# A change to a kernel

A Trainium2 kernel in raw Bass. Each change is traced through the code before it is run; then its result is given, and at the end why.

## The inputs

From the reference program:

~~~python
kernel_name = 'mk_perceiver_d1_seqx_r2_de0d68'
~~~

The reference program's inputs, by name, type and shape:

~~~text
x: float32 [8, 128, 512]
ctx_1024: float32 [8, 2048, 512]
L0_xattn_Wq: float32 [512, 512]
L0_xattn_bq: float32 [512]
L0_xattn_Wk: float32 [512, 512]
L0_xattn_bk: float32 [512]
L0_xattn_Wv: float32 [512, 512]
L0_xattn_bv: float32 [512]
L0_xattn_Wo: float32 [512, 512]
L0_xattn_bo: float32 [512]
L0_attn_w_in: float32 [512, 2048]
L0_attn_b_in: float32 [2048]
L0_attn_w_conv: float32 [4, 1024]
L0_attn_b_conv: float32 [1024]
L0_attn_w_x: float32 [1024, 96]
L0_attn_w_dt: float32 [64, 1024]
L0_attn_A_log: float32 [1024, 16]
L0_attn_D: float32 [1024]
L0_attn_w_out: float32 [1024, 512]
L0_ffn_dw_kernel: float32 [512, 1, 3]
L0_ffn_dw_bias: float32 [512]
L0_ffn_pw_w: float32 [512, 512]
L0_ffn_pw_b: float32 [512]
L0_ffn_router_w: float32 [8, 512]
L0_ffn_router_b: float32 [8]
L0_ffn_expert_w: float32 [8, 512, 512]
L0_ffn_expert_b: float32 [8, 512]
L0_ffn_out_w: float32 [512, 512]
L0_ffn_out_b: float32 [512]
L0_ffn_norm_w: float32 [512]
L0_ffn_ff_down_w: float32 [128, 512]
L0_ffn_ff_down_b: float32 [128]
L0_ffn_ff_up_w: float32 [512, 128]
L0_ffn_ff_up_b: float32 [512]
~~~

## The kernel

This version passes the check below. Parts that the changes do not touch are left out, as marked.

~~~python
from contextlib import ExitStack
from dataclasses import dataclass
import concourse.bass as bass
from concourse import mybir
F32 = mybir.dt.float32
F32R = mybir.dt.float32r
U32 = mybir.dt.uint32
ALU = mybir.AluOpType
ACT = mybir.ActivationFunctionType
AX = mybir.AxisListType
P = 128
BANK = 512
B, L, D = 8, 128, 512
KC = D // P
T = B * L
SKV = 2048
H, DH = 16, 32
HG = P // DH
CH = SKV // BANK
# ... lines 20 to 26 left out
    def sb(self, name, shape, dt=F32):
        return self.ctx.enter_context(self.nc.sbuf_tensor(f"{self.prefix}_{name}", shape, dt))
# ... lines 29 to 33 left out
class Mixing:
    SIGNALS = ("o_made", "added", "chain", "var_ready", "root_ready", "scaled", "normed", "turned", "hi_out", "lo_out",
               "biased", "wi_hi_out", "wi_lo_out", "a_stored")
    ORDER = (2, 0, 1, 3)
    xres: object
    wo: object
    wo_t: object
    bo: object
    w_in: object
    xn_hi: object
    xn_lo: object
    o_made: object
    added: object
    chain: object
    var_ready: object
    root_ready: object
    scaled: object
    normed: object
    turned: object
    hi_out: object
    lo_out: object
    biased: object
# ... lines 56 to 61 stand in the diff
    eng.bn_stats(stats, x).then_inc(chain, 1)
    eng.wait_ge(chain, base + 1)
    eng.bn_aggr(mv, stats).then_inc(chain, 1)
    eng.wait_ge(chain, base + 2)
    eng.tensor_scalar(rstd, mv[:, 1:2], EPS, None, ALU.add).then_inc(var_ready, 1)
# ... lines 67 to 70 left out
def queries(nc, x, wq_t, bq, ident_dram, ident, xt, to_split, q_scratch, q_stored):
    with ExitStack() as ctx:
        st = Stage(nc, ctx, "q")
        xn = st.sb("xn", [P, 2, D])
        xn_hi, xn_lo = st.sb("xn_hi", [P, KC, T], F32R), st.sb("xn_lo", [P, KC, T], F32R)
# ... lines 76 to 85 left out
        (w_in, chain, var_ready, root_ready, scaled, normed, turned, hi_out, lo_out, split_hi, wq_lo_out, q_made,
         q_out) = st.sems("w_in", "chain", "var_ready", "root_ready", "scaled", "normed", "turned", "hi_out", "lo_out",
# ... lines 88 to 112 left out
        def _(act):
# ... lines 114 to 128 left out
            def round_turned(b):
                act.wait_ge(turned, b + 1)
                nc.scalar.copy(xn_hi[:, :, b * L:(b + 1) * L], turned_tile(b)).then_inc(hi_out, 1)
# ... lines 132 to 152 left out
        def _(dve):
# ... lines 154 to 167 left out
            def rest_of_turned(b):
                dve.wait_ge(hi_out, b + 1)
                dve.tensor_tensor(xn_lo[:, :, b * L:(b + 1) * L], turned_tile(b),
                                  xn_hi[:, :, b * L:(b + 1) * L].bitcast(F32), ALU.subtract).then_inc(lo_out, 1)
# ... lines 172 to 188 left out
        def _(pe):
# ... lines 190 to 195 left out
            def first_rests():
# ... lines 197 to 199 left out
                pe.wait_ge(lo_out, B // 2)
# ... lines 201 to 203 left out
            def project(n):
                g, m = n // KC, n % KC
                if n >= 4:
                    pe.wait_ge(q_out, n - 3)
                cols = slice(m * P, (m + 1) * P)
                for k in range(KC):
                    x_hi, x_lo = (part[:, k, g * BANK:(g + 1) * BANK] for part in (xn_hi, xn_lo))
                    pe.matmul(qp[:, n % 4, :], wq_hi[:, k, cols], x_hi, start=(k == 0), stop=False)
                    pe.matmul(qp[:, n % 4, :], wq_lo[:, k, cols], x_hi, start=False, stop=False)
                    mm = pe.matmul(qp[:, n % 4, :], wq_hi[:, k, cols], x_lo, start=False, stop=(k == KC - 1))
                mm.then_inc(q_made, 1)
            def turn(b):
                pe.wait_ge(normed, b + 1)
                if b >= 2:
                    pe.wait_ge(lo_out, b - 1)
# ... lines 219 to 229 left out
            for n in range(1, KC):
                turn(B // 2 + n)
                project(n)
            pe.wait_ge(lo_out, B)
            for n in range(KC, 2 * KC):
                project(n)
def attention(nc, ctx_t, w_hi, w_lo, c_hi, c_lo, bk, bv, ident, q_scratch, q_stored, kv_scratch, a_scratch, mix):
    with ExitStack() as ctx:
        st = Stage(nc, ctx, "a")
        wk_hi, wk_lo, wv_hi, wv_lo = w_hi[:, 0], w_lo[:, 0], w_hi[:, 1], w_lo[:, 1]
        xres, wo, xn_hi, xn_lo, ln = mix.xres, mix.wo, mix.xn_hi, mix.xn_lo, mix
# ... lines 241 to 245 left out
        q_stack = st.sb("q_stack", [P, H, L])
        top, top_late = st.sb("top", [P, L]), st.sb("top_late", [P, L])
        neg_max = st.sb("neg_max", [P, 1])
        neg_rows = st.sb("neg_rows", [P, L])
        shift = st.sb("shift", [P, SKV])
        pt = st.sb("pt", [P, HG, CH, BANK])
        half = st.sb("half", [P, 2, BANK])
# ... lines 253 to 258 stand in the diff
        xn = k_new
        at = v_new[:].rearrange("p s (k l) -> p s k l", k=KC)
        ones = st.sb("ones", [P, L])
        bias_k = st.sb("bias_k", [P, KC])
        bias_v = st.sb("bias_v", [P, D])
        inv_t = st.sb("inv_t", [P, L])
        s_ps = st.ps("s", [P, CH, BANK])
# ... lines 266 to 271 stand in the diff
            "top_turned", "negated", "spread", "rows_out", "shifted", "exped", "halved", "quartered",
            "paired", "parted", "weighed", "totaled", "inv_out", "out_ready")
        raw_in = st.sems(*[f"raw_in{k}" for k in range(KC)])
        k_stored = st.sems("k_stored0", "k_stored1")
# ... lines 276 to 281 left out
        AHEAD = 2
        GROUPS = H // HG
        quarter = lambda r: slice(DH * r, DH * r + DH)
        cols_of = lambda c: slice(c * BANK, (c + 1) * BANK)
# ... lines 286 to 288 left out
        LAST = H * (B - 1)
        half_no = lambda h, s: LAST + 2 * h + s
        HALF = CH // 2
        in_half = lambda s: slice(s * HALF * BANK, (s + 1) * HALF * BANK)
        place_of = lambda s: s_ps[:, HALF * s:HALF * s + HALF, :]
        EARLY = B - 1
        batch_at = lambda h, lag: (h - lag) // 2 if h >= lag and (h - lag) % 2 == 0 and (h - lag) // 2 < EARLY else None
        heads_and_after = range(1, 2 * EARLY + 7)
# ... lines 297 to 300 left out
        def _(sp):
# ... lines 302 to 309 left out
            def load_stack(b, h):
                for r in range(CH):
                    sp.dma_start(stack[quarter(r), h % RING, :],
                                 kv_scratch[b, 0, h // HG, quarter(h % HG), cols_of(r)]).then_inc(stack_in[h % RING], 16)
            def load_values(b, g):
                sp.dma_start(v[:, g % 2].rearrange("p j n -> p (j n)"), kv_scratch[b, 1, g]).then_inc(v_in[g % 2], 16)
            def store_keys(b, c, p):
                sp.wait_ge(k_out, H * b + HG * c + p + 1)
                sp.dma_start(kv_scratch[b, 0, p, :, cols_of(c)], k_new[:, p % 2]).then_inc(k_stored[p % 2], 16)
            def store_values(b, c, p):
                sp.wait_ge(v_out, H * b + HG * c + p + 1)
                sp.dma_start(kv_scratch[b, 1, :, :, (KV * c + p) * P:(KV * c + p + 1) * P].rearrange("g p n -> p g n"),
                             v_new[:, p % 2].rearrange("p (g n) -> p g n", n=P)).then_inc(v_stored[p % 2], 16)
            def refill_raw(b, c, k):
                sp.wait_ge(clo_out, KC * (CH * b + c - AHEAD) + k + 1)
# ... lines 325 to 340 left out
            def slot(b, g, p, projects, final):
                h = HG * g + p
                if h < H - RING:
                    sp.wait_ge(scored, H * b + h + 1 if projects or h == 0 else half_no(h, 1))
                    sp.wait_ge(k_stored[(g + 1) % 2], 16 * 2 * CH * (b + 1))
                    load_stack(b, h + RING)
                if p == 1:
                    if g >= 2:
                        sp.wait_ge(weighed, CH * (GROUPS * b + g - 1))
# ... lines 350 to 352 left out
                if projects:
                    if p == HG - 1:
                        sp.wait_ge(scored, H * b + h + 1)
                        load_queries(b + 1, g)
                    store_keys(b + 1, g, p)
                    if h >= H - RING:
                        sp.wait_ge(scored, H * b + h + 1)
# ... lines 360 to 364 left out
            def store_out(b, g):
                sp.wait_ge(out_ready, GROUPS * b + g + 1)
                sp.dma_start(a_scratch[b, :, g, :], out_t[:, g % 2, :]).then_inc(ln.a_stored, 16)
            def heads(b, first, projects, final):
                for g in range(GROUPS):
                    for p in range(HG):
# ... lines 371 to 373 left out
                        elif p == HG - 1 and not first:
                            store_out(b - 1, GROUPS - 1)
# ... lines 376 to 379 left out
            def load_mixer_weights(n):
                for k in range(KC):
                    if n:
                        sp.wait_ge(ln.wi_lo_out, KC * (n - 1) + k + 1)
                    else:
                        sp.wait_ge(clo_out, KC * (CH * (B - 1) + CH - 1 - AHEAD) + k + 1)
                    sp.dma_start(raw[:, k], mix.w_in[:, k, mix.quarter(n)]).then_inc(raw_in[k], 16)
            def load_outputs(j):
                if j >= 2:
                    sp.wait_ge(ln.o_made, j - 1)
                sp.wait_ge(ln.a_stored, 16 * GROUPS * (j + 1))
                sp.dma_start(at[:, j % 2], a_scratch[j]).then_inc(at_in[j % 2], 16)
            sp.dma_start(wo[:], mix.wo_t).then_inc(small_in, 16)
            sp.dma_start(bo_all[:], mix.bo.partition_broadcast(P)).then_inc(small_in, 16)
# ... lines 394 to 397 left out
            for g in range(GROUPS):
                for p in range(HG):
                    h = HG * g + p
                    slot(B - 1, g, p, False, True)
                    if p == HG - 1:
                        store_out(*((B - 1, g - 1) if g >= 1 else (B - 2, GROUPS - 1)))
                    if h == 4:
# ... lines 405 to 411 stand in the diff
            def split_rest(b, c, k):
                pool.wait_ge(chi_out, KC * (CH * b + c - AHEAD) + k + 1)
                s = (c + CH) % 2
                nc.gpsimd.tensor_tensor(c_lo[:, s, k], raw[:, k], c_hi[:, s, k].bitcast(F32),
                                        ALU.subtract).then_inc(clo_out, 1)
            def halve_weights(b, g, p, fresh):
                n, w = H * b + HG * g + p, pt_head(g, p)
# ... lines 419 to 422 left out
            def add_weights(b, g, p, fresh):
                n = H * b + HG * g + p
# ... lines 425 to 429 left out
                if not (fresh and g <= 1):
                    pool.wait_ge(totaled, GROUPS * b + g - 1)
# ... lines 432 to 434 left out
            for c in range(AHEAD, CH):
# ... lines 436 to 439 left out
            def heads(b, fresh, projects, final):
                for g in range(GROUPS):
# ... lines 442 to 450 left out
            def split_mixer_rest(n, k):
                pool.wait_ge(ln.wi_hi_out, KC * n + k + 1)
                nc.gpsimd.tensor_tensor(w_lo[:, n, k], raw[:, k], w_hi[:, n, k].bitcast(F32), ALU.subtract)\
                    .then_inc(ln.wi_lo_out, 1)
            def add_output_bias(j):
                nc.gpsimd.tensor_tensor(xres[:, j, :], xres[:, j, :], bo_all[:], ALU.add).then_inc(ln.biased, 1)
            def rest_of_turned(j):
                pool.wait_ge(ln.hi_out, hi_no(j))
                nc.gpsimd.tensor_tensor(xn_lo[:, j], turned_rows, xn_hi[:, j].bitcast(F32), ALU.subtract)\
                    .then_inc(ln.lo_out, 1)
# ... lines 461 to 473 left out
        def _(act):
            act.wait_ge(small_in, 32)
            def split_head(b, c, k):
                act.wait_ge(projected, 2 * CH * (CH * b + c - 1))
                act.wait_ge(raw_in[k], 16 * (CH * b + c - AHEAD + 1))
                nc.scalar.copy(c_hi[:, (c + CH) % 2, k], raw[:, k]).then_inc(chi_out, 1)
            def bias_keys(b, c, p, src, fresh=False):
                if not (fresh and c == 0 and p < 2):
                    act.wait_ge(k_stored[p % 2], 16 * (2 * CH * b + 2 * c + p // 2))
                act.wait_ge(projected, 2 * H * b + tile_no(c, p, 0) + 1)
                nc.scalar.activation(k_new[:, p % 2], src, ACT.Identity, bias=bias_k[:, p:p + 1]).then_inc(k_out, 1)
            def exponentials(b, g, p, fresh, halves=False):
                act.wait_ge(shifted, half_no(HG * g + p, 1) if halves else H * b + HG * g + p + 1)
                if not (fresh and g == 0):
                    act.wait_ge(weighed, CH * (GROUPS * b + g - 1) + p + 1)
                    act.wait_ge(halved, HG * (GROUPS * b + g))
                nc.scalar.activation(pt_head(g, p), shift[:].rearrange("p (i n) -> p i n", n=BANK), ACT.Exp).then_inc(exped, 1)
            def copy_last_negative(h):
                act.wait_ge(spread, LAST + h + 1)
                act.wait_ge(shifted, half_no(h - 1, 1))
                nc.scalar.copy(neg_rows[:], m_ps[:, 2 * L:3 * L]).then_inc(rows_out, 1)
            def copy_negative(n, fresh=False):
                act.wait_ge(spread, n + 1)
                if not fresh:
                    act.wait_ge(shifted, n)
# ... lines 499 to 520 left out
            def round_mixer_weights(n, k):
                act.wait_ge(projected, 2 * H * B)
                act.wait_ge(raw_in[k], 16 * (CH * B - AHEAD + n + 1))
                nc.scalar.copy(w_hi[:, n, k], raw[:, k]).then_inc(ln.wi_hi_out, 1)
# ... lines 525 to 535 left out
            def round_turned(j):
                act.wait_ge(ln.turned, j + 1)
                rows = p_ps[:, 1].rearrange("p (k l) -> p k l", k=KC)
                if j < BY_POOL:
                    if j:
                        act.wait_ge(ln.lo_out, j)
                    else:
                        act.wait_ge(v_out, H * B)
                    nc.scalar.copy(turned_rows, rows).then_inc(ln.hi_out, 1)
                nc.scalar.copy(xn_hi[:, j], rows).then_inc(ln.hi_out, 1)
# ... lines 546 to 564 left out
        def _(dve):
            dve.wait_ge(small_in, 32)
            def bias_values(b, c, p, src, fresh=False):
                if not (fresh and c == 0 and p < 2):
                    dve.wait_ge(v_stored[p % 2], 16 * (2 * CH * b + 2 * c + p // 2))
                dve.wait_ge(projected, 2 * H * b + tile_no(c, p, 1) + 1)
# ... lines 571 to 577 left out
            def negative_top(n, fresh=False):
                dve.wait_ge(top_turned, n + 1)
                if not fresh:
                    dve.wait_ge(spread, n)
                dve.tensor_reduce(neg_max[:], m_ps[:, :L], AX.X, ALU.max, negate=True).then_inc(negated, 1)
            def shift_scores(n, fresh=False):
# ... lines 584 to 586 left out
                dve.tensor_tensor(shift[:].rearrange("p (k q) -> p k q", q=L),
                                  s_ps[:].rearrange("p i n -> p (i n)").rearrange("p (k q) -> p k q", q=L),
                                  neg_rows[:].unsqueeze(1).to_broadcast([P, SKV // P, L]), ALU.add).then_inc(shifted, 1)
            def top_of_half(h, s):
                dve.wait_ge(scored, half_no(h, s))
                dve.wait_ge(top_turned, half_no(h - 1, s) if h >= 2 else LAST + 1)
                dve.tensor_reduce((top_late if s else top)[:], place_of(s).rearrange("p i n -> p (i n)")
                                  .rearrange("p (k q) -> p q k", q=L), AX.X, ALU.max).then_inc(blocked, 1)
            def negative_of_halves(h):
                dve.wait_ge(top_turned, half_no(h, 1))
                dve.wait_ge(spread, LAST + h)
# ... lines 598 to 635 left out
            def add_output(j):
                dve.wait_ge(ln.o_made, j + 1)
                dve.wait_ge(ln.biased, j + 1)
                dve.tensor_tensor(xres[:, j, :], xres[:, j, :], p_ps[:, 0], ALU.add).then_inc(ln.added, 1)
            def statistics(j):
                dve.wait_ge(ln.added, j + 1)
# ... lines 642 to 653 left out
            def rest_of_turned(j):
                dve.wait_ge(ln.hi_out, hi_no(j))
                dve.tensor_tensor(xn_lo[:, j], p_ps[:, 1].rearrange("p (k l) -> p k l", k=KC),
                                  xn_hi[:, j].bitcast(F32), ALU.subtract).then_inc(ln.lo_out, 1)
# ... lines 658 to 682 left out
        def _(pe):
            def three(out, w_hi, w_lo, x_hi, x_lo, first, final):
                pe.matmul(out, w_hi, x_hi, start=first, stop=False)
                pe.matmul(out, w_lo, x_hi, start=False, stop=False)
                return pe.matmul(out, w_hi, x_lo, start=False, stop=final)
            def split_done(b, c):
                pe.wait_ge(clo_out, KC * (CH * b + c - AHEAD + 1))
# ... lines 690 to 713 left out
            def scores(b, h):
                pe.wait_ge(stack_in[h % RING], 64 * (H // RING * b + h // RING + 1))
# ... lines 716 to 721 left out
            def half_scores(h, s):
                pe.wait_ge(stack_in[h % RING], 64 * (H // RING * (B - 1) + h // RING + 1))
                pe.wait_ge(q_in[h // HG], 64 * B)
                pe.wait_ge(shifted, half_no(h - 1, s) if h >= 2 else LAST + 1)
# ... lines 726 to 731 left out
            def turn_half(h, s):
                pe.wait_ge(blocked, half_no(h, s))
                pe.wait_ge(negated, LAST + h)
                pe.transpose(m_ps[:, s * L:(s + 1) * L], (top_late if s else top)[:], ident[:]).then_inc(top_turned, 1)
            def spread_negative(n, at, fresh=False):
# ... lines 737 to 739 left out
                pe.transpose(m_ps[:, at * L:(at + 1) * L], neg_max[:].to_broadcast([P, L]), ident[:]).then_inc(spread, 1)
# ... lines 741 to 745 left out
            def weigh(b, g, i, fresh):
                if i == 0:
                    pe.wait_ge(exped, HG * (GROUPS * b + g + 1))
                    pe.wait_ge(v_in[g % 2], 16 * (GROUPS // 2 * b + g // 2 + 1))
                    if not (fresh and g == 0):
                        pe.wait_ge(out_ready, GROUPS * b + g)
# ... lines 752 to 757 left out
            def total(b, g):
                pe.wait_ge(parted, HG * (GROUPS * b + g + 1))
# ... lines 760 to 765 left out
            pe.wait_ge(k_out, H)
            pe.wait_ge(v_out, H)
# ... lines 768 to 777 left out
            def slot(b, g, p, first):
                h = HG * g + p
                n = H * b + h + 1
                pe.wait_ge(shifted, n)
# ... lines 782 to 788 left out
                pe.wait_ge(k_out, H * (b + 1) + HG * g + p)
# ... lines 790 to 794 left out
                pe.wait_ge(v_out, H * (b + 1) + HG * g + p)
                values(b + 1, g, p, p_ps[:, 1])
            def heads(b, first):
                for g in range(GROUPS):
                    for p in range(HG):
                        slot(b, g, p, first)
# ... lines 801 to 803 left out
            def project_output(h, lag, ks):
                j = batch_at(h, lag)
                if j is not None:
                    if ks[0] == 0:
                        pe.wait_ge(small_in, 64)
                        pe.wait_ge(at_in[j % 2], 16 * (j // 2 + 1))
                        if j >= 1:
                            pe.wait_ge(ln.added, j)
                        else:
                            pe.wait_ge(k_out, H * B)
                    for k in ks:
                        mm = pe.matmul(p_ps[:, 0], at[:, j % 2, k], wo[:, k, :], start=(k == 0), stop=(k == KC - 1))
                    if ks[-1] == KC - 1:
                        mm.then_inc(ln.o_made, 1)
            def turn_normalised(h):
                j = batch_at(h, 7)
                if j is not None:
# ... lines 821 to 823 left out
                    elif j:
                        pe.wait_ge(ln.lo_out, j)
                    else:
                        pe.wait_ge(v_out, H * B)
# ... lines 828 to 833 stand in the diff
                    half_scores(h, s)
                turn_normalised(h)
                turn_half(h, 0)
                project_output(h, 2, (0,))
                project_output(h, 3, (2,))
                turn_half(h, 1)
                project_output(h, 2, (1,))
# ... lines 841 to 846 stand in the diff
                    turn_normalised(H + 1)
# ... lines 848 to 853 stand in the diff
XD = DTR + 2 * N
G, BG = 2, B // 2
def mixer_in(nc, a_scratch, mix, wi_hi, wi_lo, b_in, w_conv, b_conv, w_x, ident, to_load, bc_scratch, rows, u, gate, xd):
    with ExitStack() as ctx:
# ... lines 858 to 864 stand in the diff
        wc = st.sb("wc", [P, DT, TW])
        bc = st.sb("bc", [P, DT])
        wx = st.sb("wx", [P, DT, XD])
        xn = st.sb("xn", [P, D])
# ... lines 869 to 874 left out
        tp = tp_ps[:]
        ip = st.ps("ip", [P, 4, BANK])
        (w_in_s, i_made, i_out, taps, conv_done, u_done, padded, xd_made, xd_out, a_in) = st.sems(
            "w_in", "i_made", "i_out", "taps", "conv_done", "u_done", "padded", "xd_made", "xd_out", "a_in")
# ... lines 879 to 891 stand in the diff
                sp.dma_start(wi_raw[:, s], mix.w_in[:, :, mix.quarter(2 + s)]).then_inc(wi_in[s], 16)
            sp.wait_ge(xd_out, G)
            sp.dma_start(bc_scratch, xd[DTR:XD, :]).then_inc(a_in, 16)
# ... lines 895 to 901 stand in the diff
                nc.gpsimd.tensor_tensor(wi_lo[:, s], wi_raw[:, s], wi_hi[:, s].bitcast(F32), ALU.subtract)\
                    .then_inc(ln.wi_lo_out, 1)
        @block.scalar
# ... lines 905 to 944 stand in the diff
                    make_u(c - 1)
                if n == number[DT + KC, G - 1]:
                    make_u(DT - 1)
        @block.vector
        def _(dve):
            dve.wait_ge(ln.o_made, J + 1)
            dve.wait_ge(ln.biased, J + 1)
            dve.tensor_tensor(xres[:, J, :], xres[:, J, :], op[:, 0, :], ALU.add).then_inc(ln.added, 1)
            dve.wait_ge(ln.added, J + 1)
            dve.bn_stats(stats[:], xres[:, J, :]).then_inc(ln.chain, 1)
            dve.wait_ge(ln.chain, 3 * J + 1)
            dve.bn_aggr(mv[:], stats[:]).then_inc(ln.chain, 1)
            dve.wait_ge(ln.chain, 3 * J + 2)
            dve.tensor_scalar(rstd[:], mv[:, 1:2], EPS, None, ALU.add).then_inc(ln.var_ready, 1)
            dve.wait_ge(ln.root_ready, J + 1)
            dve.reciprocal(rstd[:], rstd[:]).then_inc(ln.chain, 1)
            dve.wait_ge(ln.chain, 3 * J + 3)
            dve.tensor_scalar(shift_by[:], mv[:, 0:1], rstd[:], -1.0, ALU.mult, ALU.mult).then_inc(ln.scaled, 1)
            dve.wait_ge(ln.hi_out, J + 1 + 5)
            dve.tensor_tensor(xn_lo[:, J], tp.rearrange("p (k l) -> p k l", k=KC), xn_hi[:, J].bitcast(F32),
                              ALU.subtract).then_inc(ln.lo_out, 1)
            dve.wait_ge(w_in_s, 96)
            for c in range(DT):
                dve.wait_ge(i_out, number[c, G - 1] + 1)
# ... lines 969 to 978 left out
            for g in range(G):
# ... lines 980 to 982 left out
        def _(pe):
            def x_dbl():
                pe.wait_ge(w_in_s, 96)
                pe.wait_ge(u_done, DT)
                for g in range(G):
                    for c in range(DT):
                        mm = pe.matmul(op[0:XD, g, :], wx[:, c, :], u[:, c, g * BANK:(g + 1) * BANK],
                                       start=(c == 0), stop=(c == DT - 1))
                    mm.then_inc(xd_made, 1)
            def project(n):
# ... lines 993 to 1022 stand in the diff
def mixer_scan(nc, wd, a_neg, dsk, ident, bc_scratch, w_out, rows, places, u, gate, xd):
    with ExitStack() as ctx:
        st = Stage(nc, ctx, "s")
        PAIRS = N // 2
        TILES = G * DT
        b_row = rows
        c_row = nc.alloc_sbuf_tensor_at("s_c_row", [P, N, BANK], F32, offset=places[0])
        diag = nc.alloc_sbuf_tensor_at("s_diag", [P, PAIRS, BG, L], F32, offset=places[1])
        du, du_t, even_seen, odd_seen = (
            nc.alloc_sbuf_tensor_at(f"s_{name}", shape, F32, offset=places[1] + (4 * n + 16) * 1024)
            for n, (name, shape) in enumerate((("du", [P, 2, BANK]), ("du_t", [P, 2, BG, P]), ("even_seen", [P, 2, BANK]),
# ... lines 1034 to 1059 left out
        EARLY = 2
# ... lines 1061 to 1120 left out
        def _(act):
# ... lines 1122 to 1142 left out
            def make_diagonal(k, g):
                if g:
                    act.wait_ge(odd_driven, PAIRS * (DT - 1) + k + 1)
                for b in range(BG):
                    nc.scalar.activation(diag[:, k, b], ident[:], ACT.Copy,
                                         scale=b_turned[:, BG * g + b, 2 * k + 1:2 * k + 2]).then_inc(diag_out, 1)
# ... lines 1149 to 1182 left out
        def _(dve):
# ... lines 1184 to 1231 left out
            def finish(t):
                d = t % DT
                dve.wait_ge(summed, odd_sum_no(PAIRS * (t + 1) - 1))
                dve.scalar_tensor_tensor(out=y_ps[:, t % 2, :], in0=u[:, d, cols_of(t)], scalar=dsk[:, d:d + 1],
                                         in1=y_ps[:, t % 2, :], op0=ALU.mult, op1=ALU.add).then_inc(skipped, 1)
# ... lines 1237 to 1311 left out
E = 8
HID = D // 4
K3 = 3
def experts(nc, w, ident, iota, rows, x_hi, x_lo, ew_hi, ew_lo, pw, xres, u, u_place, r_scratch, out):
    with ExitStack() as ctx:
        st = Stage(nc, ctx, "e")
# ... lines 1318 to 1349 left out
        index = st.sb("index", [P, B, E], U32)
# ... lines 1351 to 1419 left out
        def _(pool):
            nc.gpsimd.memset(xf_t[:, :, :, 0:K3 - 1], 0.0).then_inc(padded, 1)
            nc.gpsimd.memset(ones[:], 1.0).then_inc(padded, 1)
            def rest_of_expert(e, half):
                ks = slice(2 * half, 2 * half + 2)
# ... lines 1425 to 1452 left out
        def _(act):
# ... lines 1454 to 1518 left out
            def silu_expert(e, n):
                i = NT * e + n
                act.wait_ge(made, expert_no(i))
# ... lines 1522 to 1529 left out
            for e in range(E):
                for n in range(NT):
# ... lines 1532 to 1534 left out
                    if n == 1 and e == E - 1:
                        act.wait_ge(ow_in, 16)
                        act.wait_ge(made, expert_no(NT * (E - 1) - 1))
# ... lines 1538 to 1544 left out
            for g in range(G):
                act.wait_ge(fd_made, g + 1)
                nc.scalar.activation(ff_t[:, group(g)], ps[:, g, :], ACT.Gelu, bias=fdb[:, 0:1]).then_inc(astep, 1)
        @block.vector
        def _(dve):
# ... lines 1550 to 1558 left out
            def statistics(b):
                dve.wait_ge(made, b + 1)
# ... lines 1561 to 1578 left out
            for b in range(B):
# ... lines 1580 to 1584 left out
                if b == 4:
                    dve.wait_ge(padded, PAD)
# ... lines 1587 to 1600 left out
            for g in range(G):
                dve.wait_ge(made, B + NT + g + 1)
# ... lines 1603 to 1608 left out
            for b in range(B):
                dve.wait_ge(lg_out, SCORES_OUT + b + 2)
                dve.max_index(index[:, b, :], top[:, b, :], logits[:, b, :]).then_inc(lg_out, 1)
            dve.wait_ge(lg_out, SCORES_OUT + 2 * B + 1)
            dve.tensor_copy(chosen[:], index[:]).then_inc(dstep, 1)
# ... lines 1614 to 1631 left out
            dve.wait_ge(padded, CLEARED)
# ... lines 1633 to 1652 left out
            def root_of_squares(g):
                dve.wait_ge(ss_made, g + 1)
                dve.tensor_scalar(rms[:, g], ps[:, 4 + g, 0:BG], 1.0 / D, RMS_EPS, ALU.mult, ALU.add).then_inc(dstep, 1)
# ... lines 1656 to 1658 left out
                dve.tensor_tensor(diag[:, g], ident[:].unsqueeze(1).to_broadcast([P, BG, L]),
                                  rms[:, g].unsqueeze(2).to_broadcast([P, BG, L]), ALU.mult).then_inc(dstep, 1)
            def scale_group(g):
                dve.wait_ge(rows_made, g + 1)
                for n in range(KC * g, KC * g + KC):
                    k, cols = tile_of(n)
                    dve.scalar_tensor_tensor(out=h_t[:, k, cols], in0=x1_t[:, k, cols], scalar=nw[:, k:k + 1],
                                             in1=ps[:, 4 + g, :], op0=ALU.mult, op1=ALU.mult).then_inc(h_out, 1)
            def add_output(n):
                k, cols = tile_of(n)
                dve.wait_ge(made, output_no(n))
# ... lines 1670 to 1673 left out
            def add_rows(b):
                dve.wait_ge(turned, B + 2 + b + 1)
                dve.wait_ge(padded, BIASED)
                dve.tensor_tensor(xres[:, b, :], xres[:, b, :], tp[:, b % 2, :], ALU.add).then_inc(added, 1)
            def finish(b):
                dve.wait_ge(f_made, b + 1)
                dve.wait_ge(added, b + 1)
                dve.tensor_tensor(xres[:, b, :], xres[:, b, :], ps[:, 2 + b % 4, :], ALU.add).then_inc(fin_out, 1)
            for n in range(KC + 1):
                add_output(n)
            root_of_squares(0)
            add_output(KC + 1)
            scale_group(0)
# ... lines 1687 to 1701 stand in the diff
            def turn(b, src):
                for k in range(KC):
                    mm = pe.transpose(tp[:, b % 2, k * L:(k + 1) * L], src(k), ident[:])
                mm.then_inc(turned, 1)
# ... lines 1706 to 1710 left out
            def three(out, w_hi, w_lo, x_hi, x_lo, first, final):
                pe.matmul(out, w_hi, x_hi, start=first, stop=False)
                pe.matmul(out, w_hi, x_lo, start=False, stop=False)
                return pe.matmul(out, w_lo, x_hi, start=False, stop=final)
            WHOLE = 2
            for b in range(B):
# ... lines 1717 to 1722 left out
                for c in range(DT):
                    if b < WHOLE:
                        mm = pe.matmul(ps[:, b, :], u[:, c, batch(b)], rows[:, c, :], start=(c == 0), stop=(c == DT - 1))
                    else:
                        mm = three(ps[:, b % 4, :], u_hi[:, b % 2, c], u_lo[:, b % 2, c], wo_hi[:, c], wo_lo[:, c], c == 0,
                                   c == DT - 1)
                mm.then_inc(made, 1)
                if b >= 1:
                    turn_normalised(b - 1)
            def pointwise(n):
# ... lines 1733 to 1744 left out
                mm.then_inc(made, 1)
            def route_group(g):
# ... lines 1747 to 1749 left out
                mm.then_inc(made, 1)
# ... lines 1751 to 1756 left out
            def expert(e, n):
# ... lines 1758 to 1761 left out
                if e == 0 and n in (0, KC):
                    pe.wait_ge(lo_out, n + KC)
# ... lines 1764 to 1769 left out
                mm.then_inc(made, 1)
# ... lines 1771 to 1782 left out
            def output(n):
# ... lines 1784 to 1792 left out
                for i in range(KC):
                    rows_of = slice(k * P, (k + 1) * P)
                    mm = three(ps[:, n % 4, :], ow_hi[:, i, rows_of], ow_lo[:, i, rows_of], y_hi[:, i, cols], y_lo[:, i, cols],
                               i == 0, i == KC - 1)
                mm.then_inc(made, 1)
            def squares(n):
                k, g = n % KC, n // KC
                pe.wait_ge(hp_out, square_no(n))
                for b in range(BG):
                    mm = pe.matmul(ps[:, 4 + g, b:b + 1], h_t[:, k, batch(BG * g + b)], ones[:, 0:1],
                                   start=(k == 0 and b == 0), stop=(k == KC - 1 and b == BG - 1))
                if k == KC - 1:
                    mm.then_inc(ss_made, 1)
            def spread(g):
# ... lines 1807 to 1817 stand in the diff
                turn(b, lambda k: h_t[:, k, batch(b)])
            def up(b):
                if b % BG == 0:
                    pe.wait_ge(astep, gelu_no(b // BG))
                if b >= 4:
                    pe.wait_ge(fin_out, b - 3)
                pe.matmul(ps[:, 2 + b % 4, :], ff_t[:, batch(b)], fu[:], start=True, stop=True).then_inc(f_made, 1)
            for n in range(NT):
                output(n)
                if n >= 1:
# ... lines 1828 to 1844 stand in the diff
                up(b)
def layer(nc, a, out):
    q_scratch = nc.dram_tensor("q_scratch", (B, KC, P, L), F32, kind="Internal").ap()
    kv_scratch = nc.dram_tensor("kv_scratch", (B, 2, KC, P, SKV), F32, kind="Internal").ap()
    bc_scratch = nc.dram_tensor("bc_scratch", (2 * N, T), F32, kind="Internal").ap()
    a_scratch = nc.dram_tensor("a_scratch", (B, P, KC, L), F32, kind="Internal").ap()
    r_scratch = nc.dram_tensor("r_scratch", (B * E, L), F32, kind="Internal").ap()
    with ExitStack() as ctx:
        st = Stage(nc, ctx, "l")
# ... lines 1854 to 1858 left out
        x_hi, x_lo, w_hi, w_lo = pairs
        ident, xres, wo = st.sb("ident", [P, P]), st.sb("xres", [P, B, D]), st.sb("wo", [P, KC, D])
        by_batch = lambda x: x[:].rearrange("p s k n -> p (s k n)").rearrange("p (b k l) -> p b k l", k=KC, l=L)
        mix = Mixing(xres, wo, a["wo"], a["bo"], a["w_in"], by_batch(x_hi), by_batch(x_lo), *st.sems(*Mixing.SIGNALS))
        to_split = [(a["wk"], w_hi[:, 0], w_lo[:, 0]), (a["wv"], w_hi[:, 1], w_lo[:, 1])]
        to_split += [(a["ctx"][0, s], x_hi[:, s], x_lo[:, s]) for s in range(2)]
        q_stored, = st.sems("q_stored")
        queries(nc, a["x"], a["wq"], a["bq"], a["ident"], ident, xres, to_split, q_scratch, q_stored)
        attention(nc, a["ctx"], w_hi, w_lo, x_hi, x_lo, a["bk"], a["bv"], ident, q_scratch, q_stored, kv_scratch, a_scratch,
                  mix)
# ... lines 1869 to 1871 left out
        with ExitStack() as mixer:
            sm = Stage(nc, mixer, "l")
            wd, a_neg, dsk = sm.sb("wd", [P, DIN]), sm.sb("a_neg", [P, DT, N]), sm.sb("dsk", [P, DT])
            gate, xd = sm.sb("gate", [P, DT, T]), sm.sb("xd", [P, T])
# ... lines 1876 to 1923 left out
~~~

## The check

Each version is built for the chip and then run in the instruction-level simulator with its race detector on. The run must end, and the outputs must be finite and agree with the reference within bounds. A version can fail by a data race, a semaphore race, a deadlock, NaN or inf, wrong values, a read of memory that it has not written, or a refusal by the build. The simulator fills memory that was never written with NaN and refuses most reads of bytes that still belong to an earlier tile. The race detector takes semaphore waits and drains, with what follows from them, as order. Queue order serves between TensorE's matmuls and transposes, except in the row-tile case below; on another engine it does not order a compute instruction's write after an earlier compute instruction's read, whatever the distance. It also counts as data races, when nothing orders them, two engines on one PSUM bank and 32-partition quadrant, reads included; two matmuls from different row tiles of one tiling mode into one bank and quadrant; and two Pool instructions in which different Q7 cores both read or both write the same 16 partitions, the cores being counted from each operand's start partition. A wait on an engine's compute instruction covers its earlier compute instructions. Most reads of SBUF or PSUM bytes last written under another tensor's name are refused, padding included.

## Change 1, to the kernel above

~~~diff
--- before.py
+++ after.py
@@ -56,6 +56,8 @@
     wi_hi_out: object
     wi_lo_out: object
     a_stored: object
+    last: object = None
+    first: object = None
     def quarter(self, n):
         return slice(self.ORDER[n] * BANK, (self.ORDER[n] + 1) * BANK)
 def layer_norm_steps(eng, x, out, stats, mv, rstd, root_ready, var_ready, chain, done, b, base):
@@ -253,6 +255,7 @@
         fourth = st.sb("fourth", [P, BANK])
         part = st.sb("part", [P, 2, HG, L])
         out_t = st.sb("out_t", [P, 2, L])
+        mix.last = out_t[:, (H // HG - 1) % 2, :]
         bo_all = st.sb("bo", [P, D])
         stats, mv = st.sb("stats", [P, B, 6]), st.sb("mv", [P, B, 2])
         rstd, shift_by = st.sb("rstd", [P, B]), st.sb("shift_by", [P, B])
@@ -266,6 +269,7 @@
         o_ps = st.ps("o", [P, BANK])
         m_ps = st.ps("m", [P, BANK])
         p_ps = st.ps("pj", [P, 2, BANK])
+        mix.first = p_ps[:, 0], s_ps[:, CH - 1, :]
         (small_in, chi_out, clo_out, projected, k_out, v_out, ones_out, scored, blocked, top_turned, negated,
          spread, rows_out, shifted, exped, halved, quartered, paired, parted, weighed, totaled, inv_out, out_ready) = st.sems(
             "small_in", "chi_out", "clo_out", "projected", "k_out", "v_out", "ones_out", "scored", "blocked",
@@ -405,7 +409,6 @@
                         load_mixer_weights(1)
                     if h % 2 == 1 and 2 <= (h + 1) // 2 < EARLY:
                         load_outputs((h + 1) // 2)
-            store_out(B - 1, GROUPS - 1)
         @block.gpsimd
         def _(pool):
             nc.gpsimd.memset(ones[:], 1.0).then_inc(ones_out, 1)
@@ -828,6 +831,17 @@
                     for k in range(KC):
                         mm = pe.transpose(p_ps[:, 1, k * L:(k + 1) * L], xn[:, j % 2, k * P:(k + 1) * P], ident[:])
                     mm.then_inc(ln.turned, 1)
+            def project_mixer(tile, out):
+                if tile == 0:
+                    pe.wait_ge(ln.wi_lo_out, KC)
+                    pe.wait_ge(ln.lo_out, B // 2)
+                    pe.wait_ge(ln.added, EARLY)
+                else:
+                    pe.wait_ge(shifted, half_no(H - 1, 1))
+                cols = slice(tile * P, (tile + 1) * P)
+                for k in range(KC):
+                    three(out, w_hi[:, 0, k, cols], w_lo[:, 0, k, cols], xn_hi[:, 0:B // 2, k, :], xn_lo[:, 0:B // 2, k, :],
+                          k == 0, k == KC - 1)
             weigh_last(B - 1, 0, 0, False)
             for h in range(1, H):
                 for s in range(2):
@@ -841,6 +855,7 @@
                 project_output(h, 3, (3,))
                 spread_negative(LAST + h, 2)
                 weigh_last(B - 1, h // HG, h % HG, False)
+            project_mixer(0, p_ps[:, 0])
             for i in range(CH):
                 weigh(B - 1, GROUPS - 1, i, False)
                 if i == 1:
@@ -848,6 +863,7 @@
             for h in heads_and_after[H + 1:]:
                 turn_normalised(h)
             total(B - 1, GROUPS - 1)
+            project_mixer(1, s_ps[:, CH - 1, :])
 DIN = 2 * D
 DT = DIN // P
 N, DTR, TW = 16, 64, 4
@@ -858,7 +874,7 @@
         st = Stage(nc, ctx, "m")
         xres, wo, xn_hi, xn_lo, ln = mix.xres, mix.wo, mix.xn_hi, mix.xn_lo, mix
         J = B - 1
-        at = st.sb("at", [P, KC, L])
+        at = st.sb("at", [P, KC - 1, L])
         QUARTERS = 2 * DIN // BANK
         wi_raw = rows[:].rearrange("p (s k) n -> p s k n", s=2)
         bi = st.sb("bi", [P, 2 * DT])
@@ -879,13 +895,18 @@
         wi_in = st.sems("wi_in0", "wi_in1")
         block = ctx.enter_context(nc.Block())
         ORDER = [c for q in mix.ORDER for c in range(KC * q, KC * q + KC)]
-        tiles = [(c, g) for g in range(G) for c in ORDER[:KC]] + [(c, g) for c in ORDER[KC:] for g in range(G)]
+        AHEAD = 2
+        tiles = [(c, g) for g in range(G) for c in ORDER[:KC + AHEAD]] + [(c, g) for c in ORDER[KC + AHEAD:] for g in range(G)]
         number = {tile: n for n, tile in enumerate(tiles)}
+        bank_of = lambda n: (n + 3) % 4
+        DONE = 2
+        made_no = lambda n: n + 1 - DONE
+        quarter_end = lambda s: max(n for n, (c, g) in enumerate(tiles) if c // KC == mix.ORDER[s])
         @block.sync
         def _(sp):
             sp.dma_start(bi[:], b_in).then_inc(a_in, 16)
-            sp.wait_ge(ln.a_stored, 16 * KC * B)
-            sp.dma_start(at[:], a_scratch[J]).then_inc(a_in, 16)
+            sp.wait_ge(ln.a_stored, 16 * (KC * B - 1))
+            sp.dma_start(at[:], a_scratch[J, :, 0:KC - 1, :]).then_inc(a_in, 16)
             for dst, src in ((wc, w_conv), (bc, b_conv), (wx, w_x)) + to_load:
                 sp.dma_start(dst[:], src).then_inc(w_in_s, 16)
             for s in range(2):
@@ -895,7 +916,8 @@
             sp.wait_ge(a_in, 48)
         @block.gpsimd
         def _(pool):
-            pool.wait_ge(ln.a_stored, 16 * KC * B)
+            pool.wait_ge(ln.o_made, J + 1)
+            pool.wait_ge(ln.a_stored, 16 * (KC * B - 1))
             nc.gpsimd.memset(xc[:, :, :, 0:TW - 1], 0.0).then_inc(padded, 1)
             for s in range(2):
                 pool.wait_ge(ln.wi_hi_out, 2 * KC + s + 1)
@@ -905,40 +927,42 @@
         def _(act):
             def round_w(s):
                 act.wait_ge(wi_in[s], 16)
-                act.wait_ge(i_made, G * KC * (s + 1))
+                act.wait_ge(i_made, made_no(quarter_end(s)))
                 nc.scalar.copy(wi_hi[:, s], wi_raw[:, s]).then_inc(ln.wi_hi_out, 1)
             def take_projected(n):
                 c, g = tiles[n]
-                act.wait_ge(i_made, n + 1)
+                if n >= DONE:
+                    act.wait_ge(i_made, made_no(n))
+                made = ip[:, bank_of(n), :] if n >= DONE else mix.first[n]
                 if c < DT:
                     if c >= 2 and g == 0:
                         act.wait_ge(conv_done, c - 1)
                     nc.scalar.activation(xc[:, c % 2, BG * g:BG * g + BG, TW - 1:],
-                                         ip[:, n % 4, :].rearrange("p (b l) -> p b l", l=L), ACT.Identity,
+                                         made.rearrange("p (b l) -> p b l", l=L), ACT.Identity,
                                          bias=bi[:, c:c + 1]).then_inc(i_out, 1)
                 else:
-                    nc.scalar.activation(gate[:, c - DT, g * BANK:(g + 1) * BANK], ip[:, n % 4, :], ACT.Silu,
+                    nc.scalar.activation(gate[:, c - DT, g * BANK:(g + 1) * BANK], made, ACT.Silu,
                                          bias=bi[:, c:c + 1]).then_inc(i_out, 1)
             def make_u(c):
                 act.wait_ge(conv_done, c + 1)
                 nc.scalar.activation(u[:, c, :], acc[:, c % 2].rearrange("p b l -> p (b l)"), ACT.Silu,
                                      bias=bc[:, c:c + 1]).then_inc(u_done, 1)
             act.wait_ge(a_in, 32)
-            take_projected(0)
+            for n in range(KC - 1):
+                take_projected(n)
             act.wait_ge(ln.var_ready, J + 1)
             nc.scalar.activation(rstd[:], rstd[:], ACT.Sqrt).then_inc(ln.root_ready, 1)
-            take_projected(1)
             act.wait_ge(ln.scaled, J + 1)
             nc.scalar.activation(xn[:], xres[:, J, :], ACT.Identity, bias=shift_by[:], scale=rstd[:]).then_inc(ln.normed, 1)
-            take_projected(2)
+            take_projected(KC - 1)
+            act.wait_ge(padded, 1)
+            take_projected(KC)
             act.wait_ge(ln.turned, J + 1)
             nc.scalar.copy(xn_hi[:, J], tp.rearrange("p (k l) -> p k l", k=KC)).then_inc(ln.hi_out, 1)
-            take_projected(3)
-            for n in range(KC, len(tiles)):
-                if n == G * KC:
-                    act.wait_ge(padded, 1)
-                if n in (G * KC, 2 * G * KC):
-                    round_w(n // (G * KC) - 1)
+            for n in range(KC + 1, len(tiles)):
+                for s in range(2):
+                    if n == quarter_end(s) + 1:
+                        round_w(s)
                 take_projected(n)
                 c, g = tiles[n]
                 if g == G - 1 and 1 <= c < DT:
@@ -993,30 +1017,31 @@
                 c, g = tiles[n]
                 if n >= 4:
                     pe.wait_ge(i_out, n - 3)
-                quarter = n // (G * KC)
+                quarter = mix.ORDER.index(c // KC)
                 pe.wait_ge(ln.wi_lo_out, KC * (quarter + 1) if quarter < 2 else 2 * KC + quarter - 1)
                 cols = slice(c % KC * P, (c % KC + 1) * P)
                 for k in range(KC):
                     w_hi, w_lo = wi_hi[:, quarter % 2, k, cols], wi_lo[:, quarter % 2, k, cols]
                     x_hi, x_lo = (x[:, BG * g:BG * g + BG, k, :] for x in (xn_hi, xn_lo))
-                    pe.matmul(ip[:, n % 4, :], w_hi, x_hi, start=(k == 0), stop=False)
-                    pe.matmul(ip[:, n % 4, :], w_lo, x_hi, start=False, stop=False)
-                    mm = pe.matmul(ip[:, n % 4, :], w_hi, x_lo, start=False, stop=(k == KC - 1))
+                    pe.matmul(ip[:, bank_of(n), :], w_hi, x_hi, start=(k == 0), stop=False)
+                    pe.matmul(ip[:, bank_of(n), :], w_lo, x_hi, start=False, stop=False)
+                    mm = pe.matmul(ip[:, bank_of(n), :], w_hi, x_lo, start=False, stop=(k == KC - 1))
                 mm.then_inc(i_made, 1)
-            project(0)
+            project(DONE)
             pe.wait_ge(a_in, 32)
             for k in range(KC):
-                mm = pe.matmul(op[:, 0, :], at[:, k, :], wo[:, k, :], start=(k == 0), stop=(k == KC - 1))
+                mm = pe.matmul(op[:, 0, :], at[:, k, :] if k < KC - 1 else mix.last, wo[:, k, :], start=(k == 0),
+                               stop=(k == KC - 1))
             mm.then_inc(ln.o_made, 1)
-            for n in range(1, KC - 1):
+            for n in range(DONE + 1, KC + 1):
                 project(n)
             pe.wait_ge(ln.normed, J + 1)
             for k in range(KC):
                 mm = pe.transpose(tp[:, k * L:(k + 1) * L], xn[:, k * P:(k + 1) * P], ident[:])
             mm.then_inc(ln.turned, 1)
-            project(KC - 1)
+            project(KC + 1)
             pe.wait_ge(ln.lo_out, B)
-            for n in range(KC, len(tiles)):
+            for n in range(KC + AHEAD, len(tiles)):
                 project(n)
                 if n == number[2 * DT - 2, G - 1]:
                     x_dbl()
@@ -1687,15 +1712,14 @@
             for n in range(KC + 2, NT):
                 add_output(n)
             root_of_squares(1)
-            add_rows(0)
-            add_rows(1)
             scale_group(1)
-            add_rows(2)
-            add_rows(3)
-            for b in range(BG):
+            for b in (0, 2):
+                add_rows(b)
+                add_rows(b + 1)
                 finish(b)
-                add_rows(b + BG)
+                finish(b + 1)
             for b in range(BG, B):
+                add_rows(b)
                 finish(b)
         @block.tensor
         def _(pe):
@@ -1807,11 +1831,12 @@
                 pe.wait_ge(dstep, 12 + 3 * g)
                 pe.matmul(ps[:, 4 + g, :], ones[:], diag[:, g].rearrange("p b l -> p (b l)"), start=True, stop=True)\
                   .then_inc(rows_made, 1)
-            def down(g):
-                pe.wait_ge(h_out, KC * g + KC)
-                for k in range(KC):
+            def down(g, ks):
+                for k in ks:
+                    pe.wait_ge(h_out, KC * g + k + 1)
                     mm = pe.matmul(ps[:, g, :], fd[:, k, :], h_t[:, k, group(g)], start=(k == 0), stop=(k == KC - 1))
-                mm.then_inc(fd_made, 1)
+                if ks[-1] == KC - 1:
+                    mm.then_inc(fd_made, 1)
             def turn_back(b):
                 if b >= 2:
                     pe.wait_ge(added, b - 1)
@@ -1828,17 +1853,19 @@
                     squares(n - 1)
                 if n == KC + 1:
                     spread(0)
-            down(0)
+            down(0, (0,))
             squares(NT - 1)
+            down(0, (1, 2))
+            spread(1)
+            down(0, (3,))
             turn_back(0)
             turn_back(1)
-            spread(1)
+            down(1, range(KC))
+            up(0)
+            up(1)
             turn_back(2)
             turn_back(3)
-            up(0)
-            up(1)
             up(2)
-            down(1)
             up(3)
             for b in range(BG, B):
                 turn_back(b)
~~~

### Trace

1. Hunks, in order.
 - `Mixing`: fields `last`, `first`.
 - Attention: `mix.last = out_t[:, 1, :]`; `mix.first = p_ps[:, 0], s_ps[:, 3, :]`; the final `store_out(7, 3)` goes.
 - Attention PE: `project_mixer(0, p_ps[:, 0])` after the head loop, `project_mixer(1, s_ps[:, 3, :])` after `total`.
 - `mixer_in`: `at` loses 512 bytes; `tiles`, `bank_of`, `made_no`, `quarter_end`; `a_stored` 512 becomes 496; Pool also waits `o_made`; ScalarE and PE are reordered.
 - `experts`: DVE `add_rows`/`finish` order; `down` split by k; PE tail reordered.

2. Fields. The two defaulted fields follow the required ones, and 14 signals fill `o_made` to `a_stored`, so construction holds. Both are assigned in `attention`, before `mixer_in` is built. The decorator line is left out.

3. Stores. SP calls `store_out` for (6,3) at g=0 and (7,0), (7,1), (7,2) later. That is 31 stores, or 496, equal to `16 * (KC * B - 1)`. `load_outputs(6)` needs 448. The new load takes `a_scratch[J, :, 0:3, :]`. The k=3 operand is `mix.last`, and `store_out` would have put `out_t[:, 3 % 2, :]` in slot 3, so the data agree. Shape [128,128] F32 in SBUF is legal for the stationary operand.

4. Does anything overwrite `out_t` before the PE read? Attention's space is released, and mixer tensors may cover it. Pool's memset of `xc` now waits `o_made >= 8`, which the last `op` matmul raises. ScalarE first writes `xc` at tile 4, after `padded >= 1`. `xn` is written after `scaled`, itself behind `o_made`. The DMA-filled `wc`, `bc`, `wx` have no such wait. Exact offsets are left out, so their disjointness is not provable. The old Pool wait on every `a_stored` fits `xc` lying over `out_t`. No printed overlap is harmful.

5. The last `out_t` write has no `out_ready` wait in the mixer, and tiles 0 and 1 raise no semaphore. The order must come from the end of attention's Block. SP already reuses space at once with `sp.dma_start(bi[:], b_in)`, without a wait in this block, which needs such a boundary. The Trainium skill (PSUM page) warns that a sequencer nop does not show completion, while a drain does. The Block's exit code is left out; this remains a modest risk.

6. `project_mixer(0)`. `wi_lo_out >= 4` covers quarter n=0 for all k. `lo_out >= 4` covers batches 0 to 3: turns at h=7, 9, 11, 13 precede it, and each later turn waits for the preceding rest, so the count is in order. `added >= 7` frees `p_ps[:, 0]`; batch 6 finishes its projection at h=15. Is there a deadlock? DVE must reach `add_output(6)` without needing turn 5 (now after this call) or the last weigh. Turn 6 at h=19 already requires `normed` 7, hence `added` 7, before `total`; that rules out any dependence on the last total. Turn 5 comes at i=1 of the final weigh, after the new call. If DVE ran `rest_of_turned(5)` before `add_output(6)`, a cycle would arise. DVE's call order is left out. Projection 6 ends at h=15 while turn 5 is at h=17, so the natural order is add first.

7. `project_mixer(1)`. `half_no(15, 1)` = 112+30+1 = 143, the last shift, so bank s3 has been read out by DVE. Tile 0 uses columns 0:128 of quarter 2 (c=8), tile 1 columns 128:256 (c=9), batches 0:4. This matches `tiles[0]` and `tiles[1]`. Each output is one 512-column fp32 bank, with `start` once at k=0.

8. Mixer banks. In attention, `s` takes four banks, then `o`, `m`, `pj`; if these start at 0, s3 is bank 3 and pj0 is bank 6. With `tp` and a two-bank `op` before `ip`, `ip` is banks 3 to 6. Then `bank_of(0)` = 3 names bank 6 and `bank_of(1)` = 0 names bank 3. Project 2 goes to slot 1 and 3 to slot 2. Project 4 waits `i_out >= 1` and 5 waits `i_out >= 2`, so the carried results are read first. The reads use the old names under which the bytes were written. The allocations of `tp` and `op` are left out, but the +3 fits this layout.

9. Mixer order. `tiles`: n=0..5 are c=8,9,10,11,0,1 at g=0; 6..11 the same at g=1; 12..31 the remaining pairs. PE: 2, output, 3, 4 (`i_out` 1), transposes after `normed`, 5, `lo_out` 8, then 6 onward. ScalarE: 0, 1, 2, sqrt, normalise, 3, `padded`, 4, copy `xn_hi`, 5 onward. Project 4 needs tile 0, and `padded` needs `o_made`, so the chain advances. Tile 2 waits `i_made` 1 and tile 31 waits 30.

10. Weight reuse. `quarter_end(0)` = 9, so `made_no` = 8: tiles 2..9, all complete. `quarter_end(1)` = 15, giving 14. `round_w(0)` precedes take 10; c=4 first appears at n=16 and waits `wi_lo_out` 9. `round_w(1)` precedes take 16, and c=12 at n=24 waits 10. Pool's split follows `wi_hi_out`. There is no overwrite of a live weight.

11. `xc` slots. c=0 ends at n=10, so DVE needs `i_out` 11. c=2 at n=12 waits `conv_done` 1, and n=11 triggers `make_u(0)` first. Neither waits on the other. At the end, c=12 at n=25 gives `make_u(7)`, and `x_dbl` sits after n=29, which needs only `i_out` 26.

12. Experts, `down`. `h_out` reaches k+1 after `scale_group(0)`, which follows `add_output(4)` and `add_output(5)`, freeing banks 0 and 1. Squares and spread use bank 5 between the parts, so the bank 0 accumulation survives. `spread(1)` waits `dstep` 15, after `add_output(7)`.

13. `up` and turns. `up(0)` and `up(1)` use banks 2 and 3, last read by `add_output(6)` and `(7)`, which `spread(1)` covers. Banks 4 and 5 for `up(2)` and `up(3)` are released by `h_out >= 8` in `down(1)`. `up(4)` waits `fin_out` 1. DVE: rows 0, 1, finish 0, 1. PE issues turns 0, 1, `down(1)`, up 0, 1 before turn 2, which needs `added` 1. Turns 2, 3 and up 2, 3 feed the second pair; then turn 4 (`added` 3) and up 4 feed row 4 and finish 4. No cycle forms. `turn_back(0)` has `h_out` 4 from `down(0, (3,))`, and batch 4 has 8.

14. Weighing. No printed step gives a fault. The riskiest access is PE's read of `mix.last` from released space, closed for `xc` by `pool.wait_ge(ln.o_made, J + 1)`. Next is the `added` wait against DVE's unseen order. The forecast is a pass, with the left-out layout as the main doubt.

Verdict before the run: it passes the check (chance of passing: 75 in 100).

### Result

The version passed the check.

## Why change 1 passed

A near version read memory that it had not written, or went out of bounds:

~~~text
RuntimeError: Attempt to read data for psum tensor m_ip (id: 9) accessed memory that's potentially conflicting with
  - a_pj (line 30, 
~~~

From that version to this one:

~~~diff
--- before.py
+++ after.py
@@ -58,4 +58,5 @@
     a_stored: object
     last: object = None
+    first: object = None
     def quarter(self, n):
         return slice(self.ORDER[n] * BANK, (self.ORDER[n] + 1) * BANK)
@@ -269,4 +270,5 @@
         m_ps = st.ps("m", [P, BANK])
         p_ps = st.ps("pj", [P, 2, BANK])
+        mix.first = p_ps[:, 0], s_ps[:, CH - 1, :]
         (small_in, chi_out, clo_out, projected, k_out, v_out, ones_out, scored, blocked, top_turned, negated,
          spread, rows_out, shifted, exped, halved, quartered, paired, parted, weighed, totaled, inv_out, out_ready) = st.sems(
@@ -932,12 +934,13 @@
                 if n >= DONE:
                     act.wait_ge(i_made, made_no(n))
+                made = ip[:, bank_of(n), :] if n >= DONE else mix.first[n]
                 if c < DT:
                     if c >= 2 and g == 0:
                         act.wait_ge(conv_done, c - 1)
                     nc.scalar.activation(xc[:, c % 2, BG * g:BG * g + BG, TW - 1:],
-                                         ip[:, bank_of(n), :].rearrange("p (b l) -> p b l", l=L), ACT.Identity,
+                                         made.rearrange("p (b l) -> p b l", l=L), ACT.Identity,
                                          bias=bi[:, c:c + 1]).then_inc(i_out, 1)
                 else:
-                    nc.scalar.activation(gate[:, c - DT, g * BANK:(g + 1) * BANK], ip[:, bank_of(n), :], ACT.Silu,
+                    nc.scalar.activation(gate[:, c - DT, g * BANK:(g + 1) * BANK], made, ACT.Silu,
                                          bias=bi[:, c:c + 1]).then_inc(i_out, 1)
             def make_u(c):
~~~

The weakest place is the carry of two finished projections out of attention's PSUM into the mixer. `project_mixer(0, p_ps[:, 0])` and `project_mixer(1, s_ps[:, CH - 1, :])` write under the names `a_pj` and `a_s`, and the mixer's `ip` is a later tensor, `m_ip`, over the same space (the message, which is cut short, names only `a_pj`).

The check states the deciding rule: most reads of SBUF or PSUM bytes last written under another tensor's name are refused. The near version read `ip[:, bank_of(n), :]` for every tile, and its message says that a read of `m_ip` conflicts with `a_pj`. Tile 0 is the likely reader: it is the one whose result lies in `p_ps[:, 0]`.

In this version `made = ip[:, bank_of(n), :] if n >= DONE else mix.first[n]` makes tiles 0 and 1 read through the writer's own names. Tiles 2 onward are written and read as `ip`.

Reuse of the two banks stays ordered: `project(4)` and `project(5)` wait for `i_out` 1 and 2 through `pe.wait_ge(i_out, n - 3)`, so the carried results are read before those slots are overwritten. The same naming care covers `mix.last`, an `out_t` view read by the last output matmul. Pool's wait on `ln.o_made` holds its `xc` memset until that read is done.

On a chip. No chip run of this version is shown, and a pass in the simulator leaves that open.

The trace in hindsight. The forecast was right. Step 8 decided it: tiles 0 and 1 are read "under which the bytes were written", which is the line the near version lacked; step 2 shows that `mix.first` is set first. No conclusion of a step is false, but step 6 gives too wide a reason in "each later turn waits for the preceding rest": the printed `pe.wait_ge(ln.lo_out, j)` stands under `elif j`, and the `if` before it, which takes other turns, is left out. For the batches below `BY_POOL` the printed order of the count comes from ScalarE's `act.wait_ge(ln.lo_out, j)` in `round_turned`. Recounted: 31 stores give 496; `quarter_end` is 9 and 15, giving `made_no` 8 and 14; `half_no(15, 1)` is 143.

Steps 4 to 6 and 8 leaned on left-out lines: SBUF offsets, the Block's exit, DVE's order around `add_output(6)`, and the places of `tp` and `op`. The pass settles, for this simulator, the doubts over `out_t`, the unsignalled matmuls and the deadlock. The near message confirms that `m_ip` overlaps `a_pj`; the bank numbers themselves are not printed.

To carry over. When a change leaves a result in PSUM or SBUF for a later stage whose tensors take over the space, check that its first read uses the name under which the bytes were written, and that every new write to that space waits for that read.
